# A change to a kernel

A Trainium2 kernel in Tile. Each change is traced through the code before it is run; then its result is given, and at the end why.

## The inputs

From the reference program:

~~~python
kernel_name = 'mk_gnn_preln_d1_gnn_r8_e49cb8'
_drawn_inputs = setup_inputs
def setup_inputs(seed: int=0):
    np.random.seed(seed)
    _w = jnp.asarray
    def _rec_inputs():
        import jax
        import jax.numpy as jnp
        _gk = jax.random.key(seed)
        x = -0.0003713 + 1 * jax.random.normal(jax.random.fold_in(_gk, 1), (6250, 256), jnp.float32)
        src = jax.random.randint(jax.random.fold_in(_gk, 2), (100000,), 0, 6250, jnp.int32)
        dst = jax.random.randint(jax.random.fold_in(_gk, 3), (100000,), 0, 6250, jnp.int32)
        _o = jnp.argsort(dst, stable=True)
        src = src[_o]
        dst = dst[_o]
        return (x, src, dst)
    x, src, dst = _rec_inputs()
    def _L0_gnn_setup():
        import jax, jax.numpy as jnp
        import numpy as np
        N = 6250
        E = 100000
        C = 256
        NOUT = 64
        NL = 4
        def _glorot(key, shape):
            fan_in, fan_out = (shape[-2], shape[-1])
            lim = np.sqrt(6.0 / (fan_in + fan_out)).astype(np.float32)
            return jax.random.uniform(key, shape, jnp.float32, -lim, lim)
        key = jax.random.key(seed)
        ks = jax.random.split(key, 16)
        inp = {'x': jax.random.normal(ks[0], (N, C), jnp.float32), 'src': jax.random.randint(ks[1], (E,), 0, N, jnp.int32), 'dst': jax.random.randint(ks[2], (E,), 0, N, jnp.int32), 'W1s': _glorot(ks[3], (NL - 1, C, C)), 'b1s': jax.random.normal(ks[4], (NL - 1, C), jnp.float32) * 0.01, 'W2s': _glorot(ks[5], (NL - 1, C, C)), 'b2s': jax.random.normal(ks[6], (NL - 1, C), jnp.float32) * 0.01, 'W3s': _glorot(ks[7], (NL - 1, C, C)), 'b3s': jax.random.normal(ks[8], (NL - 1, C), jnp.float32) * 0.01, 'cW1': _glorot(ks[9], (C, C)), 'cb1': jax.random.normal(ks[10], (C,), jnp.float32) * 0.01, 'cW2': _glorot(ks[11], (C, NOUT)), 'cb2': jax.random.normal(ks[12], (NOUT,), jnp.float32) * 0.01, 'cW3': _glorot(ks[13], (NOUT, C)), 'cb3': jax.random.normal(ks[14], (C,), jnp.float32) * 0.01}
        return inp
    _L0_gnn_all = _L0_gnn_setup()
    _L0_gnn_in = {k: v for k, v in _L0_gnn_all.items() if k in ('W1s', 'b1s', 'W2s', 'b2s', 'W3s', 'b3s', 'cW1', 'cb1', 'cW2', 'cb2', 'cW3', 'cb3')}
    del _L0_gnn_all
    return {'x': x, 'src': src, 'dst': dst, 'L0_gnn_W1s': _L0_gnn_in['W1s'], 'L0_gnn_b1s': _L0_gnn_in['b1s'], 'L0_gnn_W2s': _L0_gnn_in['W2s'], 'L0_gnn_b2s': _L0_gnn_in['b2s'], 'L0_gnn_W3s': _L0_gnn_in['W3s'], 'L0_gnn_b3s': _L0_gnn_in['b3s'], 'L0_gnn_cW1': _L0_gnn_in['cW1'], 'L0_gnn_cb1': _L0_gnn_in['cb1'], 'L0_gnn_cW2': _L0_gnn_in['cW2'], 'L0_gnn_cb2': _L0_gnn_in['cb2'], 'L0_gnn_cW3': _L0_gnn_in['cW3'], 'L0_gnn_cb3': _L0_gnn_in['cb3']}
def setup_inputs(seed=0):
    import zlib
    import numpy as np
    out = dict(_drawn_inputs(seed))
    spreads = {}
    factors = {'x': 36.531,
     'L0_gnn_b1s': 64.0,
     'L0_gnn_b2s': 39.015,
     'L0_gnn_b3s': 29.823,
     'L0_gnn_cb1': 200.0,
     'L0_gnn_cb2': 200.0,
     'L0_gnn_cb3': 200.0}
    for name, (base, spread) in spreads.items():
        noise = np.random.default_rng([zlib.crc32(name.encode()), seed]).standard_normal(out[name].shape)
        drawn = base * np.exp(spread * noise) if base else spread * noise
        out[name] = jnp.asarray(drawn.astype(out[name].dtype))
    for name, factor in factors.items():
        out[name] = (out[name] * factor).astype(out[name].dtype)
    return out
~~~

## The kernel

This version passes the check below. Parts that the changes do not touch are left out, as marked.

~~~python
from contextlib import ExitStack
import concourse.bass as bass
import concourse.tile as tile
from concourse import mybir
from concourse.masks import make_identity
from concourse._compat import with_exitstack
F32 = mybir.dt.float32
I32 = mybir.dt.int32
U8 = mybir.dt.uint8
F32R = mybir.dt.float32r
BF16 = mybir.dt.bfloat16
AF = mybir.ActivationFunctionType
OP = mybir.AluOpType
PSUM = bass.MemoryType.PSUM
DRAM = bass.MemoryType.DRAM
P = 128
# ... lines 17 to 36 left out
):
# ... lines 38 to 40 left out
    NLAYER = W1s.shape[0]
    NOUT = cW2.shape[1]
    EPS = 1e-5
    KC = C // P
    NT = -(-N // P)
# ... lines 46 to 52 left out
    GN = 4
    groups = [(t, min(GN, NT - t)) for t in range(0, NT, GN)]
    const = ctx.enter_context(tc.tile_pool(name="const", bufs=1))
# ... lines 56 to 67 left out
    lo = const.tile([P, NSLOT], F32, name="lo")
    off = const.tile([1, NSLOT], I32, name="off")
    slots = dram.tile([P * NSLOT, 1], I32, name="slots")
    tables = [dram.tile([N + 1, C], F32, name=f"table{l}") for l in range(NLAYER + 1)]
    for tb in tables:
        nc.scalar.dma_start(out=tb[N:N + 1, :], in_=zrow)
    def rows_io(ap, t0, n, sb, load):
        whole = n if t0 + n < NT or LAST == P else n - 1
        if whole:
            d = ap[t0 * P:(t0 + whole) * P, :].rearrange("(t p) c -> p t c", p=P)
            s = sb[:, :whole, :]
            nc.sync.dma_start(out=s if load else d, in_=d if load else s)
        if whole < n:
            d = ap[(t0 + whole) * P:N, :]
            s = sb[:LAST, whole, :]
            nc.sync.dma_start(out=s if load else d, in_=d if load else s)
    def load_x(pool, t0, n):
        xt = pool.tile([P, GN, C], F32, name="xt", bufs=3)
        if t0 + n == NT and LAST < P:
            nc.vector.memset(xt[:, n - 1, :], 0.0)
        rows_io(x, t0, n, xt, True)
        return xt
    acc3 = acc.rearrange("p (t c) -> p t c", c=C)
    def norm_relu(pool):
        for t0, n in groups:
            xt = load_x(pool, t0, n)
            for i in range(n):
                stats = pool.tile([P, nc.vector.BN_STATS_DIM], F32, name="stats")
                nc.vector.bn_stats(stats, xt[:, i, :])
# ... lines 97 to 99 left out
                nc.scalar.activation(std, mv[:, 1:2], AF.Sqrt, bias=eps)
# ... lines 101 to 103 left out
                nc.vector.tensor_scalar(h, xt[:, i, :], mv[:, 0:1], rstd[:, 0:1],
                                        op0=OP.subtract, op1=OP.mult)
                nc.scalar.activation(acc3[:, t0 + i, :], h, AF.Relu)
            rows_io(tables[0], t0, n, acc3[:, t0:t0 + n, :], False)
    with tc.tile_pool(name="prep", bufs=1) as prep, tc.tile_pool(
        name="norm", bufs=2
    ) as norm, tc.tile_pool(
        name="prep_ps", bufs=2, space=PSUM
    ) as pps, tc.tile_pool(name="prep_ps1", bufs=1, space=PSUM) as pps1:
# ... lines 113 to 146 left out
        before = prep.tile([P, P], F32, name="before")
        nc.vector.tensor_scalar(before, before_i, 0.0, None, op0=OP.is_gt)
# ... lines 149 to 153 left out
        for b in range(NB):
            nc.vector.tensor_scalar(eq[:, b, :], hi, float(b), None, op0=OP.is_equal,
                                    op1=OP.add, accum_out=cnt[:, b:b + 1])
# ... lines 157 to 159 left out
        nc.vector.tensor_scalar(tiles_i, tot, float(P - 1), None, op0=OP.add)
        nc.vector.tensor_scalar(tiles_i, tiles_i, 7, None, op0=OP.arith_shift_right)
        tiles = prep.tile([P, NB], F32, name="tiles")
        nc.vector.tensor_copy(tiles, tiles_i)
        ends = prep.tile([P, NB], F32, name="ends")
        nc.vector.tensor_tensor_scan(ends, ones_row[:, :NB], tiles, 0.0, op0=OP.mult, op1=OP.add)
        base = prep.tile([P, NB], F32, name="base")
        nc.vector.tensor_sub(base, ends, tiles)
        nc.vector.tensor_scalar(base, base, float(P), -1.0, op0=OP.mult, op1=OP.add)
        prior = pps1.tile([P, NB], F32, name="prior")
        nc.tensor.matmul(prior, before, cnt, start=True, stop=True)
# ... lines 171 to 174 left out
        nc.vector.tensor_scalar(tt_i[:NB], tot_t[:NB], float(P - 1), None, op0=OP.add)
# ... lines 176 to 180 left out
        first = prep.tile([P, 1], F32, name="first")
        nc.vector.tensor_copy(first[:NB], start_t[:NB])
        begun = prep.tile([P, NSLOT], F32, name="begun")
        nc.vector.tensor_scalar(begun[:NT], iota_t[:NT], first[:NT, 0:1], None, op0=OP.is_ge)
        for s in range(0, NSLOT, 512):
# ... lines 186 to 188 left out
            nc.vector.tensor_scalar(off[:, s:s + w], row[:, :w], -1.0, float(C),
                                    op0=OP.add, op1=OP.mult)
        rank = prep.tile([P, EC], F32, name="rank")
        nc.vector.memset(rank, 0.0)
        for b in range(NB):
            run = pps.tile([P, EC], F32, name="run")
            nc.vector.tensor_tensor_scan(run, ones_row, eq[:, b, :], base[:, b:b + 1],
                                         op0=OP.mult, op1=OP.add)
            nc.vector.copy_predicated(rank, eq[:, b, :], run)
        slot = prep.tile([P, EC], I32, name="slot")
# ... lines 199 to 201 left out
        nc.vector.tensor_scalar(slot, slot, 7, None, op0=OP.arith_shift_right)
        addr = prep.tile([P, EC], I32, name="addr")
        nc.vector.scalar_tensor_tensor(addr, lane, float(NSLOT), slot, op0=OP.mult, op1=OP.add)
        scatters = []
        for c in range(EC):
# ... lines 207 to 214 left out
            scatters.append(st.ins)
        norm_relu(norm)
        held = prep.tile([P, NSLOT], I32, name="held")
        ld = nc.sync.dma_start(out=held, in_=slots.rearrange("(p t) one -> p (t one)", p=P))
        for st in scatters:
            tc.add_manual_dep(
                ld.ins, st.name,
                mybir.DependencyInfo(mybir.DependencyClass.Sync, mybir.DependencyReason.DATA),
                reason="the scatters don't wait for each other",
            )
        nc.vector.tensor_scalar(idx, held, 7, None, op0=OP.arith_shift_right)
# ... lines 226 to 234 left out
    def load_b(name, ap):
# ... lines 236 to 238 left out
        with nc.allow_non_contiguous_dma(reason="a bias, by partition"):
# ... lines 240 to 246 left out
    layers = []
    for l in range(NLAYER):
        layers.append((
# ... lines 250 to 257 left out
    work = ctx.enter_context(tc.tile_pool(name="work", bufs=2))
    gath = ctx.enter_context(tc.tile_pool(name="gath", bufs=24))
    hots = ctx.enter_context(tc.tile_pool(name="hots", bufs=AHEAD + 4))
    ps_e = ctx.enter_context(tc.tile_pool(name="ps_e", bufs=3, space=PSUM))
    ps_m = ctx.enter_context(tc.tile_pool(name="ps_m", bufs=5, space=PSUM))
    def aggregate(table):
        rows, hot, at = {}, {}, {}
# ... lines 265 to 272 left out
        with tc.manual_schedule(engines={mybir.EngineType.DVE}):
            for j in range(AHEAD):
                ready(j)
            for j in range(NTILE):
                if j % GR == 0:
                    _, at = nc.values_load_multi_w_load_instructions(
# ... lines 279 to 284 left out
                nc.tensor.matmul(sums, hot.pop(j), rows.pop(j), start=True, stop=True)
                dest = acc[:, bass.ds(at[j % GR], C)]
                nc.vector.tensor_tensor(dest, dest, sums, OP.add)
    def dense(hin, k, w, b, m, width, name):
        mc = -(-m // P)
        mp = min(m, P)
        ht = work.tile([P, KC, GN * P], F32, name=name)
        for i in range(mc):
            ps = ps_m.tile([P, GN * P], F32, name="ps")
            for c in range(k):
                nc.tensor.matmul(ps[:mp, :width], w[:, c, i * P:i * P + mp], hin[:, c, :width],
                                 start=(c == 0), stop=(c == k - 1))
            nc.scalar.activation(ht[:mp, i, :width], ps[:mp, :width], AF.Relu, bias=b[:mp, i:i + 1])
        return ht
    def mlp(weights, mid, table):
        w1, b1, w2, b2, w3, b3 = weights
        for t0, n in groups:
            width = n * P
            ht = work.tile([P, KC, GN * P], F32, name="ht")
            for c in range(KC):
                ps = ps_m.tile([P, GN * P], F32, name="ps")
                for i in range(n):
                    nc.tensor.transpose(ps[:, i * P:(i + 1) * P],
                                        acc3[:, t0 + i, c * P:(c + 1) * P], ident)
                nc.vector.tensor_copy(ht[:, c, :width], ps[:, :width])
            h1 = dense(ht, KC, w1, b1, C, width, "h1")
            h2 = dense(h1, KC, w2, b2, mid, width, "h2")
            if table is None:
                xt = load_x(work, t0, n)
                nc.gpsimd.tensor_tensor(xt[:, :n, :], xt[:, :n, :],
                                        b3[:, None, :].to_broadcast([P, n, C]), OP.add)
                o = work.tile([P, GN, C], F32, name="o")
            for i in range(0, n, 2):
                m = min(2, n - i)
                ps = ps_m.tile([P, 2, C], F32, name="ps")
                for q in range(m):
                    cols = slice((i + q) * P, (i + q + 1) * P)
                    if table is None:
                        nc.tensor.matmul(ps[:, q, :], h2[:mid, 0, cols], w3, start=True, stop=True)
                    else:
                        for c in range(KC):
                            nc.tensor.matmul(ps[:, q, :], h2[:, c, cols], w3[:, c, :],
                                             start=(c == 0), stop=(c == KC - 1))
                if table is None:
                    nc.vector.tensor_tensor(o[:, i:i + m, :], ps[:, :m, :], xt[:, i:i + m, :], OP.add)
                else:
                    nc.vector.tensor_tensor(acc3[:, t0 + i:t0 + i + m, :], ps[:, :m, :],
                                            b3[:, None, :].to_broadcast([P, m, C]), OP.add)
            if table is None:
                rows_io(out, t0, n, o, False)
            else:
                rows_io(table, t0, n, acc3[:, t0:t0 + n, :], False)
    for l in range(NLAYER):
        aggregate(tables[l])
        mlp(layers[l], C, tables[l + 1])
    aggregate(tables[NLAYER])
    mlp(head, NOUT, None)
# ... lines 342 to 362 left out
):
# ... lines 364 to 366 left out
    NLAYER = W1s.shape[0]
    NOUT = cW2.shape[1]
    EPS = 1e-5
    KC = C // P
    NT = -(-N // P)
# ... lines 372 to 374 left out
    GSUB = 64 // GD
    HW = NT * GD
    W = 512
# ... lines 378 to 389 left out
    gone = [(0, 4), (4, 4), (8, 4), (12, 4), (16, 3), (44, 4), (48, 1)]
    panels = [(19, 3), (22, 4), (26, 4), (30, 4), (34, 3), (37, 3), (40, 4), (44, 4)]
    S0 = 2 * panels[0][0]
    assert gone[-2] == panels[-1] and sorted(
        b + i for b, n in gone[:-2] + gone[-1:] + panels for i in range(n)) == list(range(NT))
    NQ = len(gone)
    PW = 4 * T
    left = [T * sum(n for _, n in gone[:q]) for q in range(NQ + 1)]
    const = ctx.enter_context(tc.tile_pool(name="const", bufs=1))
    dram = ctx.enter_context(tc.tile_pool(name="dram", bufs=1, space=DRAM))
    ps_g = ctx.enter_context(tc.tile_pool(name="ps_g", bufs=1, space=PSUM))
    ps_m = ctx.enter_context(tc.tile_pool(name="ps_m", bufs=2, space=PSUM))
# ... lines 402 to 412 left out
    tables = [dram.tile([N, C], F32, name=f"table{l}") for l in range(NLAYER + 1)]
    w31d = [dram.tile([P, (KC + 1) * C], F32, name=f"w31_{l}") for l in range(NLAYER)]
    mats = [dram.tile([P, n, NT * P], U8, name=f"mat{p}") for p, (_, n) in enumerate(panels)]
    def rows_io(ap, t0, n, sb, load):
        whole = n if t0 + n < NT or LAST == P else n - 1
        if whole:
            d = ap[t0 * P:(t0 + whole) * P, :].rearrange("(t p) c -> p t c", p=P)
            s = sb[:, :whole, :]
            nc.sync.dma_start(out=s if load else d, in_=d if load else s)
        if whole < n:
            for r0, r1 in ((0, LAST // 16 * 16), (LAST // 16 * 16, LAST)):
                d = ap[(t0 + whole) * P + r0:(t0 + whole) * P + r1, :]
                s = sb[r0:r1, whole, :]
                nc.sync.dma_start(out=s if load else d, in_=d if load else s)
    def load_w(name, ap, pool, queue, **kw):
        k = ap.shape[0] // P
        w = pool.tile([P, k, ap.shape[1]], F32, name=name, **kw)
        queue.dma_start(out=w, in_=ap.rearrange("(k p) n -> p k n", p=P))
        return w
    def load_biases(pool):
        R = 3 * NLAYER + 2
# ... lines 434 to 441 left out
        bias = const.tile([P, KC, R], F32, name="bias")
        def turn():
            ps = ps_m.tile([P, W], F32, name="ps")
            for k in range(KC):
                nc.tensor.transpose(ps[:, k * R:(k + 1) * R], rows[:, k * P:(k + 1) * P],
                                    ident[:R, :R])
            nc.scalar.copy(bias, ps[:, :KC * R].rearrange("p (k r) -> p k r", k=KC))
        n = NLAYER + 1
        return turn, ([bias[:, :, l] for l in range(n)],
                      [bias[:, :, n + l] for l in range(NLAYER)] + [bias[:, :, R - 1]],
                      [bias[:, :, n + NLAYER + l] for l in range(NLAYER)])
    def fused(pool, w3_aps, w1_aps):
        loaded = []
        def load(l):
            if l < NLAYER:
                loaded.append((load_w("w3", w3_aps[l], pool, nc.scalar, bufs=2),
# ... lines 458 to 461 left out
        for l in range(NLAYER):
            w3, w1 = loaded[l]
            w3t = pool.tile([P, KC, C], F32, name="w3t", bufs=1)
            for k in range(KC):
                ps = ps_m.tile([P, W], F32, name="ps")
                for i in range(KC):
                    nc.tensor.transpose(ps[:, i * P:(i + 1) * P], w3[:, i, k * P:(k + 1) * P],
                                        ident)
                nc.scalar.copy(w3t[:, k, :], ps[:, :C])
# ... lines 471 to 474 left out
            for i in range(KC + 1):
                ps = ps_m.tile([P, W], F32, name="ps")
                for k in range(KC):
                    left = w3t[:, k, i * P:(i + 1) * P] if i < KC else b3b[:, k, :]
                    nc.tensor.matmul(ps[:, :C], left, w1[:, k, :], start=(k == 0),
                                     stop=(k == KC - 1))
                nc.scalar.copy(w[:, i, :], ps[:, :C])
# ... lines 482 to 493 left out
    def ask(n):
        for _ in range(min(n, len(asks))):
            to, e, at = asks.pop(0)
            got = nc.gpsimd.indirect_dma_start(
                out=to, out_offset=None, in_=e.rearrange("(o e) -> o e", o=1),
                in_offset=bass.IndirectOffsetOnAxis(ap=at, axis=1),
            )
            after(got, "edges are asked for a few at a time")
    def look(pool):
        firsts_i = pool.tile([1, EB], I32, name="near_i", bufs=1)
        with nc.allow_non_contiguous_dma(reason="each tile's first destination"):
            nc.sync.dma_start(out=firsts_i, in_=bass.AP(tensor=dst.tensor, offset=dst.offset,
                                                        ap=[[0, 1], [P, EB]]))
        FAR = 1 << 20
        run = pool.tile([P, EC + 1], I32, name="run", bufs=1)
        nc.gpsimd.memset(run, FAR)
# ... lines 510 to 522 left out
        nc.gpsimd.tensor_scalar(edge, edge, 0.5, None, op0=OP.add)
# ... lines 524 to 527 left out
        for h in range(2):
            e0, e1 = h * (EB // 2), EB // 2 if h == 0 else EB
            ps = ps_m.tile([P, W], F32, name="ps")
            nc.tensor.matmul(ps[:NSUB, :e1 - e0], ones[0:1, :NSUB], firsts[:, e0:e1],
                             start=True, stop=True)
            nc.vector.tensor_scalar(junk[:NSUB, e0:e1], ps[:NSUB, :e1 - e0], low[:NSUB, 0:1], None,
                                    op0=OP.is_lt, op1=OP.add, accum_out=half[:NSUB, h:h + 1])
        at = pool.tile([P, 1], F32, name="at_f", bufs=1)
        nc.vector.tensor_tensor(at[:NSUB], half[:NSUB, 0:1], half[:NSUB, 1:2], OP.add)
        nc.vector.tensor_scalar(at[:NSUB], at[:NSUB], -1.0, float(P), op0=OP.add, op1=OP.mult)
        nc.vector.tensor_scalar(at[:NSUB], at[:NSUB], 0.0, float(E - NEAR), op0=OP.max, op1=OP.min)
        at_i = pool.tile([P, 1], I32, name="at_i", bufs=1)
        nc.vector.tensor_copy(at_i[:NSUB], at[:NSUB])
# ... lines 541 to 547 left out
        for q, (b, _) in enumerate(gone):
# ... lines 549 to 561 left out
        for q in range(GSUB + 1):
            if q < DV:
                nc.vector.tensor_scalar(junk[:NSUB], near[:NSUB], float(GD * q), None,
                                        op0=OP.is_lt, op1=OP.add, accum_out=less[:NSUB, q:q + 1])
            else:
                nc.scalar.activation(junk2[:NSUB], near[:NSUB], AF.Sign, bias=edge[:NSUB, q:q + 1],
                                     accum_out=less[:NSUB, q:q + 1])
                yield
        nc.vector.tensor_scalar(less[:NSUB, DV:], less[:NSUB, DV:], -0.5, float(NEAR // 2),
                                op0=OP.mult, op1=OP.add)
        first = pool.tile([P, GSUB + 1], F32, name="first", bufs=1)
        nc.vector.tensor_scalar(first[:NSUB], less[:NSUB], at[:NSUB, 0:1], None, op0=OP.add)
        starts = pool.tile([NSUB, GSUB], I32, name="starts", bufs=1)
        nc.vector.tensor_scalar(starts, first[:NSUB, :GSUB], float(E - P), None, op0=OP.min)
        wd = pool.tile([P, GSUB, P], I32, name="wd", bufs=1)
        ws = pool.tile([P, GSUB, P], I32, name="ws", bufs=1)
        for q in range(GSUB):
            for w, e in ((wd, dst), (ws, src)):
                asks.append((w[:NSUB, q, :], e, starts[:, q:q + 1]))
# ... lines 581 to 583 left out
        some = pool.tile([P, NQ, PW], F32, name="rel", bufs=1)
        nc.vector.tensor_copy(both[:NSUB, 0:1], first[:NSUB, 0:1])
# ... lines 586 to 589 left out
        ps = ps_m.tile([P, W], F32, name="ps")
        for q in range(NQ):
            nc.tensor.matmul(ps[:PW, 2 * q:2 * q + 2], sel[:NSUB, q, :], both[:NSUB, :],
                             start=True, stop=True)
        spread = pool.tile([P, NQ, 2], F32, name="spread", bufs=1)
        nc.vector.tensor_copy(spread[:PW], ps[:PW, :2 * NQ].rearrange("p (q t) -> p q t", t=2))
        part = pool.tile([P, NQ], F32, name="part", bufs=1)
        nc.vector.scalar_tensor_tensor(part[:PW], spread[:PW, :, 1], float(-T), spread[:PW, :, 0],
                                       op0=OP.mult, op1=OP.add)
        for q, (b, _) in enumerate(gone):
            nc.vector.tensor_scalar(part[:PW, q:q + 1], part[:PW, q:q + 1], place[:PW, 0:1],
                                    float(T * P * b), op0=OP.add, op1=OP.add)
# ... lines 602 to 607 left out
        nc.vector.tensor_scalar(base[:PW], spread[:PW, :, 1], -1.0, None, op0=OP.add)
        gds = pool.tile([P, 2, NQ, P], I32, name="near_i", bufs=1)
        gd, gs = gds[:, 0], gds[:, 1]
        for q, (_, n) in enumerate(gone):
            for w, e in ((gd, dst), (gs, src)):
                asks.append((w[:n * T, q, :], e, from_i[:n * T, q:q + 1]))
        yield
        H = GSUB // 4
        for q0 in range(0, GSUB, H):
# ... lines 617 to 625 left out
            nc.vector.scalar_tensor_tensor(f[:NSUB], r[:NSUB], 1.0, hi[:NSUB],
                                           op0=OP.add, op1=OP.add)
# ... lines 628 to 634 left out
            for t, o in ((r, cT), (f, loT)):
                for i in range(0, H, 4):
                    ps = ps_m.tile([P, W], F32, name="ps")
                    for k in range(4):
                        nc.tensor.transpose(ps[:, k * NSUB:(k + 1) * NSUB], t[:NSUB, i + k, :],
                                            ident[:NSUB, :NSUB])
                    nc.scalar.copy(o[:, q0 + i:q0 + i + 4, :],
                                   ps[:, :4 * NSUB].rearrange("p (q s) -> p q s", q=4)[:, :, S0:])
# ... lines 643 to 646 left out
        for q, (_, n) in enumerate(gone):
# ... lines 648 to 652 left out
        for t, o in ((fd, rel), (fs, idx)):
            ps = ps_m.tile([P, W], F32, name="ps")
            for q, (_, n) in enumerate(gone):
                nc.tensor.transpose(ps[:, left[q]:left[q + 1]], t[:n * T, q, :],
                                    ident[:n * T, :n * T])
            if o is rel:
                nc.vector.tensor_scalar(o, ps[:, :left[NQ]], -1.0, None, op0=OP.add)
            else:
                nc.vector.tensor_copy(o, ps[:, :left[NQ]])
# ... lines 662 to 674 left out
        nc.vector.scalar_tensor_tensor(wrong[:NSUB, 2:3], first[:NSUB, GSUB:], float(E),
# ... lines 676 to 684 left out
        bad = ps_m.tile([P, W], F32, name="ps")
        nc.tensor.matmul(bad[:1, :4], ones[:, 0:1], wrong, start=True, stop=True)
        total = pool.tile([1, 1], F32, name="total", bufs=1)
        nc.vector.tensor_reduce(total, bad[:1, :4], axis=mybir.AxisListType.X, op=OP.add)
        nc.vector.tensor_scalar(good, total, 0.0, None, op0=OP.is_equal)
        yield
    def normed(pool, ps_t, ps_z):
# ... lines 692 to 698 left out
        def load(t0):
# ... lines 700 to 703 left out
            rows_io(x, t0, n, xs[t0], True)
        def moments(s):
# ... lines 706 to 710 left out
            if (i0 + n) % G == 0 or i0 + n == NT:
# ... lines 712 to 714 left out
                nc.scalar.activation(std[:, :m], mv[:, t0:t0 + m, 1], AF.Sqrt, bias=eps)
# ... lines 716 to 718 left out
        def scale(s):
            i0, n = pairs[s]
            h[s] = pool.tile([P, 2, C], F32, name="h", bufs=2)
            for i in range(i0, i0 + n):
                nc.scalar.activation(h[s][:, i - i0, :], xs[i // G * G][:, i % G, :], AF.Relu,
                                     bias=shift[:, i:i + 1], scale=rstd[:, i:i + 1])
        def turn(s):
            n = pairs[s][1]
            hs = h.pop(s)
            pt = ps_t.tile([P, W], F32, name="agg")
# ... lines 729 to 735 left out
        def times(s):
            n = pairs[s][1]
            t = ht.pop(s)
            zp[s] = ps_z.tile([P, W], F32, name="bp")
# ... lines 740 to 750 left out
        def low(s):
            i0, n = pairs[s]
            nc.vector.tensor_tensor(XY[:, i0:i0 + n, C:],
                                    zp.pop(s)[:, :n * C].rearrange("p (i c) -> p i c", c=C),
                                    XY[:, i0:i0 + n, :C].bitcast(F32), OP.subtract)
        def keep(s):
            i0, n = pairs[s]
            rows_io(tables[0], i0, n, zs.pop(s), False)
# ... lines 759 to 764 left out
        for s in range(len(pairs) + 5):
            if s % (G // 2) == 0 and s and s * 2 + 3 * G < NT:
                load(s * 2 + 3 * G)
            for lag, f in ((3, high), (0, scale), (1, turn), (2, times), (-G, moments), (3, low),
                           (5, keep)):
                if 0 <= s - lag < len(pairs) and (f is not moments or s - lag >= G):
                    f(s - lag)
            yield
    with tc.manual_schedule():
        with tc.tile_pool(name="prep", bufs=2) as prep, tc.tile_pool(
            name="ps_t", bufs=2, space=PSUM
        ) as ps_t, tc.tile_pool(name="ps_z", bufs=2, space=PSUM) as ps_z:
# ... lines 777 to 783 left out
            turn_biases, (b1, b2, b3) = load_biases(prep)
            ahead_w = fused(prep, [W3s[l] for l in range(NLAYER)],
                            [W1s[l + 1] for l in range(NLAYER - 1)] + [cW1])
# ... lines 787 to 794 left out
            for _ in range(2 * NLAYER):
# ... lines 796 to 804 left out
        work = ctx.enter_context(tc.tile_pool(name="work", bufs=1))
        mat = {}
        weights = {}
        def load_weights(l):
            w2 = load_w("w2", W2s[l] if l < NLAYER else cW2, work, nc.sync)
            if l < NLAYER:
                w3 = work.tile([P, KC + 1, C], F32, name="w3")
# ... lines 812 to 820 left out
        batches = [(p, s, q0) for p, (b0, n) in enumerate(panels)
                   for s in range(2 * b0, 2 * (b0 + n)) for q0 in range(0, GSUB, BATCH)]
# ... lines 823 to 838 left out
                lo = hots.tile([P, BATCH, P], BF16, name="lo", bufs=2)
                one_hot(lo, lanes, pairs[s][:, 1, q0:q0 + BATCH, :], P)
                hot[k] = [lo]
        def high_hot(hots, k):
            if k < len(batches):
# ... lines 844 to 846 left out
                hot[k].append(hi)
        def build(hots, ats, ps_b):
# ... lines 849 to 852 left out
            step = 0
            for k, (p, s, q0) in enumerate(batches):
                i, half = divmod(s - 2 * panels[p][0], 2)
                if half == 0 and q0 == 0:
                    at = ats.tile([P, NT, P], U8, name="at", bufs=2)
                lo, hi = hot.pop(k)
                if q0 == 0:
                    pair(hots, k + each)
                for q in range(0, BATCH, 2):
# ... lines 862 to 865 left out
                    bp = ps_b.tile([P, W], F32, name="bp")
# ... lines 867 to 871 left out
                    o = at[:, :, d:d + 2 * GD].rearrange("p h (i d) -> p h i d", i=2)
                    v = bp[:, :2 * HW].rearrange("p (i h d) -> p h i d", i=2, d=GD)
                    step += 1
                    if step % 4:
# ... lines 876 to 878 left out
                    if half and q0 + q + 2 == GSUB:
                        own = at[:, panels[p][0] + i, :]
                        nc.vector.tensor_tensor(own, own, ident, OP.add)
                        nc.sync.dma_start(out=mats[p][:, i, :], in_=at.rearrange("p h d -> p (h d)"))
                    yield
        CH = 7
        def fetch(l, p):
            n = panels[p][1]
            c = len(mat.setdefault((l, p), [])) * P
# ... lines 888 to 902 stand in the diff
            nc.scalar.copy(XY[:, j:j + m, :C], z[:, :m, :])
            later(1, lambda: nc.vector.tensor_tensor(XY[:, j:j + m, C:], z[:, :m, :],
                                                     XY[:, j:j + m, :C].bitcast(F32), OP.subtract))
        def reload(l, j):
            if (l, j) in used and (l, j) in kept and l < NLAYER:
                wanted.append((l, j))
                bring()
        def bring():
            while wanted and lent[0] < BACK:
                l, j = wanted.pop(0)
                lent[0] += 1
                z = work.tile([P, 1, C], F32, name="back", bufs=BACK)
                if j == NT - 1 and LAST < P:
                    nc.vector.memset(z, 0.0)
                rows_io(tables[l + 1], j, 1, z, True)
                def back(j=j, z=z):
                    split(j, 1, z)
                    later(1, given)
                later(5, back)
# ... lines 922 to 935 stand in the diff
                    h2.append(work.tile([P, KC, W], F32, name="h2"))
                ps = ps_m.tile([P, W], F32, name="ps")
# ... lines 938 to 945 stand in the diff
                if end:
                    xt = late.tile([P, 2, C], F32, name="xt", bufs=3)
                    if b0 + i + m == NT and LAST < P:
                        nc.vector.memset(xt[:, m - 1, :], 0.0)
                    rows_io(x, b0 + i, m, xt, True)
                    nc.vector.tensor_tensor(xt[:, :m, :], xt[:, :m, :],
                                            w3[1][:, None, :].to_broadcast([P, m, C]), OP.add)
                ps = ps_m.tile([P, W], F32, name="ps")
                for q in range(m):
                    nodes = slice((i + q) * P, (i + q + 1) * P)
                    o = ps[:, q * C:(q + 1) * C]
                    if end:
                        nc.tensor.matmul(o, h2[0][:mp, 0, nodes], w3[0], start=True, stop=True)
                    else:
                        for c in range(KC):
                            nc.tensor.matmul(o, h2[0][:, c, nodes], w3[:, c, :],
                                             start=(c == 0), stop=(c == KC - 1))
# ... lines 963 to 973 stand in the diff
                    blocks = range(b0 + i, b0 + i + m)
                    kept.update((l, j) for j in blocks)
                    if all((l, j) in used for j in blocks):
                        split(b0 + i, m, z)
                    else:
                        for j in blocks:
                            reload(l, j)
# ... lines 981 to 993 stand in the diff
                self.first = None
                self.end = ends[l] - TAIL
                self.blocks = [(b, n, i, left[q] + i * T)
                               for q, (b, n) in enumerate(gone) for i in range(n)
                               if l == 0 or (b, n) != panels[-1]]
                self.alone = {b + i for b, n, i, _ in self.blocks}
                self.visits = [(g, rounds) for g in range(len(self.blocks)) for rounds in VISITS[l > 0]]
                self.n = len(self.visits)
                self.rows = {}
                self.order = [(g, k, h) for g, rounds in self.visits for k in self.tiles(rounds)
                              for h in range(2)]
                self.upto = [0]
                for _, rounds in self.visits:
                    self.upto.append(self.upto[-1] + 2 * len(self.tiles(rounds)))
# ... lines 1008 to 1013 stand in the diff
            def send(self, upto):
                while self.sent < min(upto, len(self.order)):
                    g, k, h = self.order[self.sent]
                    t = gath.tile([P, C], F32, name="rows")
                    self.rows[g, h, k] = t
                    o = self.blocks[g][3] + h * TS + k
                    got = nc.gpsimd.indirect_dma_start(
                        out=t, out_offset=None, in_=tables[self.l][:, :],
                        in_offset=bass.IndirectOffsetOnAxis(ap=idx[:, o:o + 1], axis=0),
                    )
                    after(got, "rows are asked for evenly over a layer")
                    self.sent += 1
            def advance(self):
                if self.first is None:
# ... lines 1028 to 1035 stand in the diff
                g, rounds = self.visits[v]
                o = self.blocks[g][3]
                self.hots = {}
                for r in rounds:
                    hot = work.tile([P, 2, 2, Q], F32, name="hot", bufs=6)
                    for i, k in enumerate(ROUNDS[r]):
                        if k is not None:
                            self.hots[r, i] = hot[:, i, :, :]
                            nc.vector.tensor_tensor(
                                hot[:, i, :, :],
# ... lines 1046 to 1048 left out
            def add(self):
                v = self.done
                g, rounds = self.visits[v]
                b, n, i, _ = self.blocks[g]
# ... lines 1053 to 1057 left out
                for r in rounds:
                    for h in range(2):
                        for m, k in enumerate(ROUNDS[r]):
                            if k is not None:
# ... lines 1062 to 1065 left out
                self.done += 1
                if self.done < self.n:
                    self.one_hots(self.done)
                if end:
                    self.finish(b, n, i, self.sums)
            def finish(self, b, n, g, sums):
                u = work.tile([P, C], F32, name="u", bufs=1)
                nc.vector.tensor_tensor(u, XY[:, b + g, :C].bitcast(F32),
                                        XY[:, b + g, C:].bitcast(F32), OP.add)
                used.add((self.l, b + g, 0))
                if (self.l, b + g, 1) in used:
                    used.add((self.l, b + g))
# ... lines 1078 to 1086 stand in the diff
                    i = g % 2
                    for c in range(KC):
# ... lines 1089 to 1101 stand in the diff
        units = [(0, -1, j) for j in range(PRE)] + [
# ... lines 1103 to 1109 stand in the diff
            beside = panels[p + 1][1] / 3 if l == 0 and p >= 0 else 0
            when.append(when[-1] + (panels[p][1] + 2 + beside if p >= 0 else 7))
        VISITS = [[[0, 1, 2], [3, 4, 5]], [[0, 1, 2], [3, 4, 5]]]
        layers = [Gathered(l) for l in range(NLAYER + 1)]
        ready, ring = [PRE], {}
        def prepare(u):
            while ready[0] < min(u, len(units)):
                l, p, j = units[ready[0]]
                if l and late is None:
                    return
                if j % CH == 0:
                    while len(mat.get((l, p), ())) < min(NT, j + 3 * CH):
                        fetch(l, p)
                    if j >= NT - 2 * CH and ready[0] + NT < len(units):
                        fetch(*units[ready[0] + NT][:2])
                n = panels[p][1]
                a = rings.tile([P, W], F32R, name="a")
                o = a[:, :n * P].rearrange("p (i d) -> p i d", i=n)
                if l == 0 or j % 2 == 0:
                    nc.scalar.copy(o, mat[l, p][j])
                else:
                    nc.vector.tensor_copy(o, mat[l, p][j])
                ring[ready[0]] = a
                ready[0] += 1
        def product(l, p, ps_a, beside):
            b0, n = panels[p]
            w = n * P
# ... lines 1137 to 1143 stand in the diff
                    goal = goals[u - PRE]
                    while built[0] < goal:
                        next(beside)
                        built[0] += 1
                a = ring.pop(u)
                for c in range(KC):
                    for half in range(2):
                        o = half * C + c * P
                        mm = nc.tensor.matmul(agg[c][:, :w], XY[:, j, o:o + P], a[:, :w],
# ... lines 1153 to 1155 left out
                if p == last[l]:
                    used.add((l, j, 1))
                    if (l, j, 0) in used or j not in layers[l].alone:
                        used.add((l, j))
                        reload(l, j)
            h1 = work.tile([P, KC, W], F32, name="h1", bufs=2)
            hurry = p == last[l]
            for c in range(KC):
                if hurry and c:
                    nc.vector.tensor_scalar(h1[:, c, :w], agg[c][:, :w], b1[l][:, c:c + 1], 0.0,
                                            op0=OP.add, op1=OP.max)
# ... lines 1167 to 1173 stand in the diff
        for l, p, j in units[PRE:PRE + NT * (last[0] + 1)]:
            need = GSUB * sum(n for _, n in panels[:p + 1])
            front = (GSUB * panels[p + 1][1]) * min(j + 1, NT - 2 * CH - 3) // (NT - 2 * CH - 3)
            even = GSUB * panels[0][1] + EARLY + (
                total - GSUB * panels[0][1] - EARLY) * (p * NT + j + 1) // ((last[0] + 1) * NT - 2)
            goals.append(min(total, max(need + front, even)))
        late = None
        chunks = ctx.enter_context(tc.tile_pool(name="chunks", bufs=1))
        with tc.tile_pool(name="hots", bufs=1) as hots, tc.tile_pool(
            name="ats", bufs=1
        ) as ats, tc.tile_pool(name="rings", bufs=AHEAD + 2) as rings, tc.tile_pool(
            name="gath", bufs=24
        ) as gath, tc.tile_pool(
            name="ps_a", bufs=2, space=PSUM
        ) as ps_a, tc.tile_pool(name="ps_b", bufs=2, space=PSUM) as ps_b:
            layers[0].begin(0)
            layers[0].send(layers[0].upto[1])
            beside = build(hots, ats, ps_b)
            while now[0] < PRE:
# ... lines 1193 to 1199 stand in the diff
                        fetch(0, 0)
            for p in range(last[0] + 1):
                product(0, p, ps_a, beside)
            assert next(beside, None) is None and built[0] == total
        late = ctx.enter_context(tc.tile_pool(name="late", bufs=1))
        rings = ctx.enter_context(tc.tile_pool(name="rings2", bufs=AHEAD + 6))
        gath = ctx.enter_context(tc.tile_pool(name="gath2", bufs=26))
        ps_a = ctx.enter_context(tc.tile_pool(name="ps_a2", bufs=4, space=PSUM))
# ... lines 1208 to 1215 stand in the diff
    ctx: ExitStack,
    tc: tile.TileContext,
    x: bass.AP,
    src: bass.AP,
    dst: bass.AP,
    W1s: bass.AP,
    b1s: bass.AP,
    W2s: bass.AP,
    b2s: bass.AP,
# ... lines 1225 to 1233 left out
):
# ... lines 1235 to 1239 left out
    done = nc.values_load(good[0:1, 0:1], min_val=0, max_val=1)
    with tc.If(done == 0):
# ... lines 1242 to 1246 left out
def kernel(**inputs):
# ... lines 1248 to 1252 left out
    for name in _INS:
        a = _np.ascontiguousarray(inputs[name])
        arrays[f"in_{name}_dram"] = a
        args.append(nc.dram_tensor(f"in_{name}_dram", a.shape, mybir.dt.from_np(a.dtype), kind="ExternalInput").ap())
    shape, dtype = _OUT
    args.append(nc.dram_tensor("out_0_dram", shape, mybir.dt.from_np(_np.dtype(dtype)), kind="ExternalOutput").ap())
# ... lines 1259 to 1262 left out
~~~

## The check

Each version is built for the chip and then run in the instruction-level simulator with its race detector on. The run must end, and the outputs must be finite and agree with the reference within bounds. A version can fail by a data race, a semaphore race, a deadlock, NaN or inf, wrong values, a read of memory that it has not written, or a refusal by the build. The simulator fills memory that was never written with NaN and refuses most reads of bytes that still belong to an earlier tile. Tile gives a tile its slot at its first write; tiles of one tag take their slots in the order in which the code first writes them, while other ready work may be reordered; a deadlock over slots is found when the kernel is built.

## Change 1, to the kernel above

~~~diff
--- before.py
+++ after.py
@@ -888,15 +888,38 @@
             at = chunks.tile([P, 4, CH * P], U8, name="at", bufs=5)
             nc.sync.dma_start(out=at[:, :n, :], in_=mats[p][:, :, c:c + CH * P])
             mat[l, p].extend(at[:, :n, j * P:(j + 1) * P] for j in range(CH))
-        due, now, free = [], [0], [0]
+        due, jobs, now, free = [], [], [0], [0]
         def later(n, fn):
             due.append((now[0] + n, fn))
-        def tick():
+        def job(first, last, fn):
+            jobs.append((now[0] + first, now[0] + last, fn))
+        queue = []
+        def step(visit):
+            g = queue[0]
+            first, last = g["first"], g["last"]
+            if now[0] < max(first, free[0]) or not (
+                    visit or last <= now[0] or any(o["hurry"] for o in queue)):
+                return
+            g["steps"].pop(0)()
+            free[0] = now[0] + (2 if g["hurry"] else 4)
+            if g["steps"]:
+                g["first"], g["last"] = now[0] + g["far"], now[0] + g["far"] + SPAN
+            else:
+                queue.pop(0)
+        def tick(layer):
             now[0] += 1
             run = [f for t, f in due if t <= now[0]]
             due[:] = [(t, f) for t, f in due if t > now[0]]
             for f in run:
                 f()
+            visit = layer.meets()
+            for task in list(jobs):
+                first, last, fn = task
+                if first <= now[0] and (visit or last <= now[0]):
+                    jobs.remove(task)
+                    fn()
+            if queue:
+                step(visit)
         used, kept, wanted, lent = set(), set(), [], [0]
         BACK = 3
         def split(j, m, z):
@@ -922,14 +945,12 @@
         def given():
             lent[0] -= 1
             bring()
-        def mlp(l, b0, n, h1, hurry):
+        def mlp(l, b0, n, h1, hurry, far):
             w = n * P
             end = l == NLAYER
             mid = NOUT if end else C
             mp = min(mid, P)
-            start = max(now[0] + (1 if hurry else FAR - 2), free[0])
-            apart = 4 if hurry else FAR + 2
-            free[0] = start + apart + (n + 1) // 2 + (1 if hurry else 2)
+            soon = 1 if hurry else 2
             h2 = []
             def second(i):
                 if i == 0:
@@ -938,8 +959,8 @@
                 for c in range(KC):
                     nc.tensor.matmul(ps[:mp, :w], weights[l][0][:, c, i * P:i * P + mp],
                                      h1[:, c, :w], start=(c == 0), stop=(c == KC - 1))
-                later(2, lambda: nc.scalar.activation(h2[0][:mp, i, :w], ps[:mp, :w], AF.Relu,
-                                                      bias=b2[l][:mp, i:i + 1]))
+                later(soon, lambda: nc.scalar.activation(h2[0][:mp, i, :w], ps[:mp, :w], AF.Relu,
+                                                         bias=b2[l][:mp, i:i + 1]))
             def third(i):
                 m = min(2, n - i)
                 w3 = weights[l][1]
@@ -963,11 +984,12 @@
                 v = ps[:, :m * C].rearrange("p (q c) -> p q c", c=C)
                 if end:
                     z = work.tile([P, 2, C], F32, name="zz", bufs=3)
-                    later(2, lambda: nc.vector.tensor_tensor(z[:, :m, :], v, xt[:, :m, :], OP.add))
-                    later(4, lambda: rows_io(out, b0 + i, m, z, False))
+                    later(soon, lambda: nc.vector.tensor_tensor(z[:, :m, :], v, xt[:, :m, :],
+                                                                OP.add))
+                    later(soon + 1, lambda: rows_io(out, b0 + i, m, z, False))
                     return
                 z = work.tile([P, 2, C], F32, name="zz", bufs=3)
-                later(2, lambda: nc.vector.tensor_tensor(
+                later(soon, lambda: nc.vector.tensor_tensor(
                     z[:, :m, :], v, w3[:, KC:, :].to_broadcast([P, m, C]), OP.add))
                 def store():
                     rows_io(tables[l + 1], b0 + i, m, z, False)
@@ -981,13 +1003,17 @@
                     if sum(1 for k, _ in kept if k == l) == NT:
                         layers[l + 1].begin(now[0])
                         later(1, lambda: load_weights(l + 1))
-                later(3 - hurry, store)
-            def at(t, fn):
-                due.append((t, fn))
-            for i in range(-(-mid // P)):
-                at(start + i, lambda i=i: second(i))
-            for i in range(0, n, 2):
-                at(start + apart + i // 2, lambda i=i: third(i))
+                later(2 * soon - 1, store)
+            def seconds():
+                for i in range(-(-mid // P)):
+                    second(i)
+            def thirds():
+                for i in range(0, n, 2):
+                    third(i)
+            wait = 1 if hurry else far - 2
+            queue.append(dict(steps=[seconds, thirds], first=now[0] + wait,
+                              last=now[0] + wait + (0 if hurry else SPAN),
+                              far=2 if hurry else far, hurry=hurry))
         class Gathered:
             def __init__(self, l):
                 self.l, self.sent, self.done = l, 0, 0
@@ -1008,6 +1034,10 @@
             @staticmethod
             def tiles(rounds):
                 return sorted({k for r in rounds for k in ROUNDS[r] if k is not None})
+            def meets(self):
+                t = when[min(now[0], len(units))]
+                return self.first is not None and self.done < self.n and t >= self.first + (
+                    self.upto[self.done + 1] - self.upto[1]) * self.pace
             def begin(self, t):
                 self.first = when[t] + LEAD
                 self.pace = (when[self.end] - self.first) / (self.upto[-1] - self.upto[1])
@@ -1028,8 +1058,7 @@
                     return
                 t = when[min(now[0], len(units))]
                 self.send(int((t - self.first + LEAD) / self.pace) + 1)
-                while self.done < self.n and t >= self.first + (
-                        self.upto[self.done + 1] - self.upto[1]) * self.pace:
+                while self.meets():
                     self.send(self.upto[self.done + 1])
                     self.add()
             def one_hots(self, v):
@@ -1078,9 +1107,6 @@
                     reload(self.l, b + g)
                 later(1, lambda: after(nc.vector.tensor_tensor(u, u, sums[:, :C], OP.add),
                                        "a full product stands behind the sums"))
-                if g == 0:
-                    self.h1 = work.tile([P, KC, W], F32, name="h1", bufs=2)
-                h1 = self.h1
                 def turn():
                     if g % 2 == 0:
                         self.pt = ps_g.tile([P, KC, 2 * P], F32, name="pt")
@@ -1089,13 +1115,20 @@
                         nc.tensor.transpose(self.pt[:, c, i * P:(i + 1) * P],
                                             u[:, c * P:(c + 1) * P], ident)
                     if i == 1 or g == n - 1:
+                        if g < 2:
+                            self.h1 = work.tile([P, KC, W], F32, name="h1", bufs=2)
+                        h1 = self.h1
                         for c in range(KC):
                             nc.scalar.activation(h1[:, c, (g - i) * P:(g + 1) * P],
                                                  self.pt[:, c, :(i + 1) * P], AF.Relu,
                                                  bias=b1[self.l][:, c:c + 1])
                     if g == n - 1:
-                        mlp(self.l, b, n, h1, b == gone[-1][0])
-                later(2 if b == gone[-1][0] else FAR, turn)
+                        mlp(self.l, b, n, h1, b == gone[-1][0], far)
+                far = FAR - 2 if b == self.blocks[-2][0] else FAR
+                if b == gone[-1][0]:
+                    later(2, turn)
+                else:
+                    job(far - 2, far - 2 + SPAN, turn)
         EARLY = 8
         PRE = (GSUB * panels[0][1] + EARLY) // 2
         last = [len(panels) - 1 - (l == 0) for l in range(NLAYER + 1)]
@@ -1103,7 +1136,7 @@
             (l, p, j) for l in range(NLAYER + 1) for p in range(last[l] + 1) for j in range(NT)]
         sums = ps_g.tile([P, W], F32, name="sums")
         LEAD, TAIL = 100, 8
-        FAR = 7
+        FAR, SPAN = 7, 6
         ends = [PRE + NT * sum(k + 1 for k in last[:l + 1]) for l in range(NLAYER + 1)]
         when = [0.0]
         for l, p, _ in units:
@@ -1137,7 +1170,7 @@
             agg = [ps_a.tile([P, W], F32, name="agg") for _ in range(KC)]
             for j in range(NT):
                 u = now[0]
-                tick()
+                tick(layers[l])
                 layers[l].advance()
                 prepare(u + 1 + (AHEAD if l == 0 else AHEAD + 2))
                 if beside is not None:
@@ -1167,7 +1200,7 @@
                 else:
                     nc.scalar.activation(h1[:, c, :w], agg[c][:, :w], AF.Relu,
                                          bias=b1[l][:, c:c + 1])
-            mlp(l, b0, n, h1, hurry)
+            mlp(l, b0, n, h1, hurry, FAR)
         load_weights(0)
         total = GSUB * sum(n for _, n in panels)
         built, goals = [0], []
@@ -1193,7 +1226,7 @@
                 for _ in range(2):
                     next(beside)
                     built[0] += 1
-                tick()
+                tick(layers[0])
                 layers[0].advance()
                 if built[0] == GSUB * panels[0][1]:
                     for _ in range(3):
@@ -1208,8 +1241,8 @@
         for l in range(1, NLAYER + 1):
             for p in range(last[l] + 1):
                 product(l, p, ps_a, None)
-        while due:
-            tick()
+        while due or jobs or queue:
+            tick(layers[NLAYER])
             layers[NLAYER].advance()
 @with_exitstack
 def kernel_body(
~~~

### Trace

1. The diff, hunk by hunk.
 - Hunk 1: adds `jobs`, `job`, `queue` and `step`; `tick` takes a layer, computes `visit`, and runs jobs and one queue step.
 - Hunks 2 to 4: `mlp` gains `far`. Its fixed start times become a queue entry with steps `seconds` and `thirds`. The delays become `soon` (1 or 2), touching `ps` (ps_m, 2 banks), `h2` (work, bufs 1), `zz` and `xt` (3 each).
 - Hunks 5 and 6: `meets` is factored out of `advance`.
 - Hunks 7 and 8: in `finish`, `h1` (work, bufs 2) is taken inside `turn`, and `turn` becomes a job except for block 48.
 - The rest: `SPAN = 6`, new call arguments, and a final loop that also drains jobs and queue.

2. Names. Does a local capture break? `step`, `tick` and `job` bind `first` and `last` as locals or parameters, so the outer list `last` is intact. `build` has its own `step = 0`, and `load_w` has its own parameter `queue`. `far` in `finish` is bound after `def turn` but before any call. `SPAN` is bound before the first tick. `meets` tests `self.first is not None and self.done < self.n` before indexing `upto` or reading `pace`. No unbound name appears in the printed lines.

3. `ps`, two slots. `seconds` now takes both at one tick t, with their readers at t+soon. The next step is held by `free[0] = now[0] + (2 if g["hurry"] else 4)`, so t+2 against readers at t+1, or t+4 against t+2. `tick` runs due functions before `step`. `thirds` with n=4 also takes two (i=0, 2), n=3 takes m=2 and m=1, and n=1 takes one. Each reader therefore precedes the next pair's matmuls in written order, so no slot cycle arises.

4. `h2`, `zz`, `xt`.
 - `h2`: `thirds` runs no sooner than `far` = 2 (hurry) or 5 ticks after `seconds`, while the Relu comes at 1 or 2, so it is written before it is read. The next group's `seconds` stands behind these `thirds` in the queue, so one `h2` slot suffices.
 - `zz`, hurry: add and `store` both fall due at +1. The add is appended first and `run` keeps list order, so the store reads written data. `split`'s low half follows at +2.
 - `zz`, otherwise: add +2, store +3, low half +4. At the output end the store is at `soon + 1`, after the add.
 - The next `thirds` is at least 4 ticks on and its add later still, so three `zz` and three `xt` slots hold two live tiles safely.

5. `u`, one slot. `turn` may now drift: does the next `finish` overwrite `u` first? The job opens at +5 and is forced at +11. GD is not printed; `bp[:, :2 * HW]` within 512 fp32 and the GSUB batching suggest GD=4, hence GSUB=16 and PRE=28.
 - Layer 0: `when[363]` is about 2473. Less 100, over 47 visit intervals (rounds taken as near equal in size), that is about 50 units, or 6.9 to 8.4 ticks per visit.
 - A block has two visits, so the next `finish` is about 14 ticks on and the intermediate visit fires the job at about +7.
 - Later layers have 40 visits, about 8 to 10 ticks each.
 The transposes thus come before the overwrite, and after the `u` plus sums add at +1, since the earliest job opens at +3.

6. `pt` and the per-group `h1`. With n=4: g=0 writes half of `pt`; g=1 takes `h1` (`if g < 2`) and reads `pt`; g=2 takes a new `pt`; g=3 reads it and calls `mlp`. With n=3, g=2 uses `self.h1` taken at g=1. With n=1, g=0 takes it. Each column range of `h1` is written before `mlp` queues its read. Could block 48's `later(2, turn)` overtake its predecessor's job? The predecessor finishes about 14 to 16 ticks earlier and its job is forced at +9 (far=5, 3+6). No overtaking.

7. `h1` slots, mid layer. Group tiles live from `turn` g=1 to `seconds` after g=3: about 28 ticks in layer 0 (more in later layers) plus at most 11, plus any queue wait. A product tile appears every 49 ticks. If a product and a group meet in the queue, the worst wait is about 28 ticks: second step by +11, third by +24, free +4. The next group's `h1` is first written about 28 ticks (more in later layers) after the previous group's enqueue, and the next product's 49 later. At most two are live.

8. `h1` slots, end of a layer, where three tiles crowd. Let E be `ends[l]`.
 - Later layers: block 48 finishes at E-8 and its first visit is near E-16. Block 18 finishes near E-24, with job E-21 to E-15. The visit at E-16 runs `turn`. The entry opens E-13, forced E-7, and the visit at E-8 runs `seconds`, releasing that `h1`.
 - At E-6, block 48's `turn` writes its `h1` and queues a hurry entry. The predecessor's `thirds` opens at E-3 and runs, with free E+1.
 - At E the last product writes its `h1`: only 48's is also live. 48: `seconds` E+1, `thirds` E+3. Last panel: E+5 and E+7.
 - Layer 0 gives E-14 for block 47's `turn` and again E-8 for `seconds`.
 A slip of two ticks puts the predecessor's `seconds` at E-6, still before E. Two slots hold.

9. `XY` for the next layer: can a later store leave stale blocks for `product`? The predecessor group's store lands near E (thirds E-3, +3), with all its blocks already in `used`, so `split` writes directly. Blocks 16 to 18 are needed from E+16, 44 to 47 from E+44, and 48 at E+48. The last panel's split lands near E+8 and its low half at E+9. Reloads go three per six ticks from E-48; the 40th comes in at E+30 and is split by E+36, and block 39 is read at E+39. This path is hardly moved by the diff.

10. `begin` and weights. `begin` of layer l + 1 still fires only when `kept` has all NT blocks, near E+8, so its gathers follow every table store in written order. `load_weights(l + 1)` follows a tick later, after every matmul and add on the old weights. The first new `mlp` comes past E+49. The pace shifts only slightly.

11. Ending and engines. `while due or jobs or queue` keeps ticking, and every job and step has a finite `last` and `free`. `min(now[0], len(units))` bounds `when`. Correcting step 1's summary: operands and engines are unchanged; only placement moves. VectorE and ScalarE read PSUM with the same operands, and cross-engine waits are Tile's. The body of `after` is left out, but its printed uses are not altered.

12. Weighing. No printed line yields a reader placed before its writer or a third live tile in a two-slot tag. The riskiest new access is the last product's `h1` write at E. It is closed by the visit at E-8, which frees the predecessor's tile. The remaining risk lies in left-out constants that set the visit spacing. The forecast is a pass.

Verdict before the run: it passes the check (chance of passing: 86 in 100).

### Result

The version passed the check. It also gave the right result on a Trainium2 chip.

## Why change 1 passed

A near version deadlocked:

~~~text
DeadlockException: Deadlock detected!
Tile h2_3276 (needed by I-3335, InstActivation from kernel.py::950) is waiting for a slot of tag 'h2' (without tag= or offset=, a tile's tag is its name) of pool 'work' (bufs=1); all of that tag's slots are held by h2_3147.
Tile bp_3400 (needed by I-3401, InstMatmult from kernel.py::868) is waiting for a slot of tag 'bp' (without tag= or offset=, a tile's tag is its name) of pool 'ps_b' (bufs=2); all of that tag's slots are held by bp_3368, bp_3394.
[cut]
~~~

From that version to this one (the hunks that bear on the fault; 3 others are left out):

~~~diff
--- before.py
+++ after.py
@@ -892,6 +892,19 @@
         def later(n, fn):
             due.append((now[0] + n, fn))
-        def job(first, last, fn, alone=False):
-            jobs.append((now[0] + first, now[0] + last, fn, alone))
+        def job(first, last, fn):
+            jobs.append((now[0] + first, now[0] + last, fn))
+        queue = []
+        def step(visit):
+            g = queue[0]
+            first, last = g["first"], g["last"]
+            if now[0] < max(first, free[0]) or not (
+                    visit or last <= now[0] or any(o["hurry"] for o in queue)):
+                return
+            g["steps"].pop(0)()
+            free[0] = now[0] + (2 if g["hurry"] else 4)
+            if g["steps"]:
+                g["first"], g["last"] = now[0] + g["far"], now[0] + g["far"] + SPAN
+            else:
+                queue.pop(0)
         def tick(layer):
             now[0] += 1
@@ -902,11 +915,10 @@
             visit = layer.meets()
             for task in list(jobs):
-                first, last, fn, alone = task
-                if first <= now[0] and (visit or last <= now[0]) and not (
-                        alone and now[0] < free[0]):
+                first, last, fn = task
+                if first <= now[0] and (visit or last <= now[0]):
                     jobs.remove(task)
-                    if alone:
-                        free[0] = now[0] + 4
                     fn()
+            if queue:
+                step(visit)
         used, kept, wanted, lent = set(), set(), [], [0]
         BACK = 3
@@ -996,16 +1008,11 @@
                 for i in range(-(-mid // P)):
                     second(i)
-                if not hurry:
-                    job(far, far + SPAN, thirds, True)
             def thirds():
                 for i in range(0, n, 2):
                     third(i)
-            if hurry:
-                start = max(now[0] + 1, free[0])
-                free[0] = start + 4
-                due.append((start, seconds))
-                due.append((start + 2, thirds))
-            else:
-                job(far - 2, far - 2 + SPAN, seconds, True)
+            wait = 1 if hurry else far - 2
+            queue.append(dict(steps=[seconds, thirds], first=now[0] + wait,
+                              last=now[0] + wait + (0 if hurry else SPAN),
+                              far=2 if hurry else far, hurry=hurry))
         class Gathered:
             def __init__(self, l):
~~~

The easiest place to break is `h2`, whose pool `work` has `bufs=1`. `seconds` of one group queues the Relus that write `h2` and only that group's `thirds` frees it, so no other group's Relus into `h2` may be written between them. In this version `step` takes `g = queue[0]`, and `queue.pop(0)` runs only once both steps are done, so every later group, hurried ones included, waits its turn.

The near version had no such pairing. For a group not hurried, `seconds` ended with `job(far, far + SPAN, thirds, True)`, while `free[0]` kept others away for only 4 ticks; hurried steps went straight into `due`. Another group's `seconds` could fall in the gap.

The message agrees: h2_3276, needed by the activation I-3335, waits for the only slot, held by h2_3147. Likely the `thirds` that would free it stand later on TensorE, behind I-3401, which waits for a `bp` slot whose evacuation stands behind the blocked activation; those evacuation lines are left out. `bp` belongs to `ps_b`, open only during layer 0's build, so the clash lies there. Which two groups met is not printed.

The rule comes from the code (one slot, manual order) and the message. The passing version also ran right on a chip.

The trace in hindsight. Step 4 decided it: "The next group's `seconds` stands behind these `thirds` in the queue, so one `h2` slot suffices".

Step 1 miscounts hunks. "Hunks 2 to 4" omits the queue entry, which is in hunk 5; "Hunks 5 and 6" for `meets` are 6 and 7; "Hunks 7 and 8" for `finish` are 8 and 9.

Step 5 guesses GD=4 and equal rounds, since those lines are left out; steps 7 and 8 rest on that spacing. Step 12 ranks `h1` as riskiest, whereas the near version broke at `h2`. The pass settles the doubt over two `h1` slots and one `u` slot for this build, without confirming the guessed tick counts.

To carry over. When a manually scheduled change moves the writer and the last reader of a one-slot tile into separately delayed tasks, check that no other group's writer can be placed between them, hurried paths included.
